# A change to a kernel

A Trainium2 kernel in Tile for eight cores. Each change is traced through the code before it is run; then its result is given, and at the end why.

## The inputs

From the reference program:

~~~python
kernel_name = 'mk_adj_ffn_d1_adj_r2_d6138a'
_drawn_inputs = setup_float32
def setup_float32(seed: int=0):
    np.random.seed(seed)
    _w = jnp.asarray
    def _rec_inputs():
        import jax
        import jax.numpy as jnp
        _gk = jax.random.key(0)
        x = -0.0005207 + 1.001 * jax.random.normal(jax.random.fold_in(_gk, 1), (4096, 128), jnp.float32)
        _w = (1.0 + jnp.arange(4096, dtype=jnp.float32)) ** (-0.5)
        _w = _w / _w.mean()
        _pij = jnp.clip(0.000976562 * _w[:, None] * _w[None, :], 0.0, 1.0)
        _a = jax.random.uniform(jax.random.fold_in(_gk, 2), (4096, 4096)) < _pij
        _a = jnp.logical_or(_a, jnp.swapaxes(_a, -1, -2))
        _a = jnp.logical_or(_a, jnp.eye(4096, dtype=bool))
        _af = _a.astype(jnp.float32)
        _af = _af * jax.random.uniform(jax.random.fold_in(_gk, 3), (4096, 4096), jnp.float32, 0.05, 2.05)
        adj = _af
        return (x, adj)
    x, adj = _rec_inputs()
    def _L0_gnn_setup():
        import jax, jax.numpy as jnp
        import numpy as np
        N = 4096
        D = 128
        CUTOFF = 1.0
        MU = 1.0
        SIGMA = 0.5
        def sensitivity(r, mu, sigma):
            return jnp.exp(-(1.0 / r - 1.0 / mu) ** 2 / (2.0 * sigma * sigma))
        key = jax.random.key(0)
        k_z, k_d, k_w = jax.random.split(key, 3)
        z = jax.random.normal(k_z, (N, D), dtype=jnp.float32)
        dist_matrix = jax.random.uniform(k_d, (N, N), dtype=jnp.float32) * 2.0 + 0.05
        W = jax.random.normal(k_w, (D, D), dtype=jnp.float32)
        B = jnp.zeros((D,), dtype=jnp.float32)
        return {'z': z, 'dist_matrix': dist_matrix, 'W': W, 'B': B}
    _L0_gnn_all = _L0_gnn_setup()
    _L0_gnn_in = {k: v for k, v in _L0_gnn_all.items() if k in ('W', 'B')}
    del _L0_gnn_all
    def _L0_ffn_setup():
        import jax, jax.numpy as jnp
        import numpy as np
        N_EXPERTS = 8
        TOP_K = 2
        key = jax.random.key(0)
        ks = jax.random.split(key, 5)
        B, T, C, E, H = (8, 1024, 128, 8, 341)
        scale = 1.0 / np.sqrt(C)
        return {'x': jax.random.normal(ks[0], (B, T, C), dtype=jnp.float32), 'router_w': jax.random.normal(ks[1], (E, C), dtype=jnp.float32) * scale, 'w1': jax.random.normal(ks[2], (E, H, C), dtype=jnp.float32) * scale, 'w2': jax.random.normal(ks[3], (E, C, H), dtype=jnp.float32) * (1.0 / np.sqrt(H)), 'w3': jax.random.normal(ks[4], (E, H, C), dtype=jnp.float32) * scale}
    _L0_ffn_all = _L0_ffn_setup()
    _L0_ffn_in = {k: v for k, v in _L0_ffn_all.items() if k in ('router_w', 'w1', 'w2', 'w3')}
    del _L0_ffn_all
    return {'x': x, 'adj': adj, 'L0_gnn_W': _L0_gnn_in['W'], 'L0_gnn_B': _L0_gnn_in['B'], 'L0_ffn_router_w': _L0_ffn_in['router_w'], 'L0_ffn_w1': _L0_ffn_in['w1'], 'L0_ffn_w2': _L0_ffn_in['w2'], 'L0_ffn_w3': _L0_ffn_in['w3']}
def setup_float32(seed=0):
    import zlib
    import numpy as np
    out = dict(_drawn_inputs(seed))
    spreads = {'L0_gnn_B': (0.0, 0.418)}
    factors = {}
    for name, (base, spread) in spreads.items():
        noise = np.random.default_rng([zlib.crc32(name.encode()), seed]).standard_normal(out[name].shape)
        drawn = base * np.exp(spread * noise) if base else spread * noise
        out[name] = jnp.asarray(drawn.astype(out[name].dtype))
    for name, factor in factors.items():
        out[name] = (out[name] * factor).astype(out[name].dtype)
    return out
def setup_inputs():
    return {k: jnp.asarray(v).astype(jnp.bfloat16) for k, v in setup_float32(0).items()}
~~~

## The kernel

This version passes the check below.

~~~python
import math
import concourse.bass as bass
from concourse import mybir
from concourse.kernels.custom_comms.operand import DstId, remote_transfer
from concourse.libnrt import PhysicalAddress, get_dma_mask_from_physical, logical_to_physical_core_id
from concourse.masks import make_identity
A = mybir.ActivationFunctionType
O = mybir.AluOpType
X = mybir.AxisListType.X
BF = mybir.dt.bfloat16
F16 = mybir.dt.float16
F32 = mybir.dt.float32
I16 = mybir.dt.int16
EG = mybir.EngineType
PSUM = bass.MemoryType.PSUM
GROUPS = [list(range(8))]
E, H, C = 8, 341, 128
HC = (128, 128, 85)
WSLOT = 2 * H + 3 * C
B0 = 1.0 / 18.03125
SUM = 8.5
LO_BITS = float(0x3D80)
BIG = 1152.0
BELOW1 = 1.0 - 2.0**-9
PE_SUM = (0, 1, 2)
SIGN = {0: 0, 1: 0, 2: 0, 5: 1024}
RT2 = math.sqrt(2.0)
GC = math.sqrt(math.pi) / 2
UNITS = [
    (0, 0, 512),
    (0, 512, 512),
    (0, 1024, 1024),
    (0, 2048, 2048),
    (1, 0, 2048),
    (1, 2048, 2048),
    (2, 0, 2048),
    (2, 2048, 2048),
    (3, 0, 2048),
    (3, 2048, 1024),
    (3, 3072, 1024),
]
NU = len(UNITS)
def input_shard_spec():
    m = ("core_a", "core_b", "hbm")
    return {
        "adj": (m, None),
        "x": (m, None),
        "L0_ffn_w1": (m, None, None),
        "L0_ffn_w2": (m, None, None),
        "L0_ffn_w3": (m, None, None),
    }
def kernel(tc, ins, outs):
    nc = tc.nc
    x, adj = ins["x"], ins["adj"]
    out = outs[0]
    V, S, G, T = nc.vector, nc.scalar, nc.gpsimd, nc.tensor
    with (
        tc.sbuf_pool(name="const", bufs=1) as cp,
        tc.sbuf_pool(name="adj", bufs=6) as ap,
        tc.sbuf_pool(name="work", bufs=3) as wp,
        tc.sbuf_pool(name="small", bufs=2) as sp,
        tc.tile_pool(name="psum", bufs=1, space=PSUM) as pp,
        tc.tile_pool(name="dram", bufs=1, space=bass.MemoryType.DRAM) as dp,
    ):
        def bank(nm, tag="t"):
            return pp.tile([128, 512], F32, name=nm, tag=tag, bufs={"t": 5, "acc": 2, "misc": 1}[tag])
        man = tc.manual_schedule(engines={EG.PE, EG.Activation, EG.DVE, EG.Pool})
        man.__enter__()
        xt = cp.tile([128, 4, C], BF, name="xt")
        adj4 = adj[:, :].rearrange("(p b) j -> b p j", b=4)
        rt = {}
        def load(u):
            b, c0, n = UNITS[u]
            rt[u] = ap.tile([128, n], BF, name=f"r{u}", tag="r")
            nc.sync.dma_start(out=rt[u][:], in_=adj4[b, :, c0 : c0 + n])
        load(0)
        nc.sync.dma_start(out=xt[:], in_=x[:, :].rearrange("(b p) f -> p b f", p=128))
        wg = cp.tile([128, C], BF, name="wg")
        S.dma_start(out=wg[:], in_=ins["L0_gnn_W"][:, :])
        bg = cp.tile([128, C], BF, name="bg")
        S.dma_start(out=bg[:], in_=ins["L0_gnn_B"][:].unsqueeze(0).to_broadcast([128, C]))
        w1 = cp.tile([128, 3, C], BF, name="w1")
        w3 = cp.tile([128, 3, C], BF, name="w3")
        w2 = cp.tile([128, H], BF, name="w2")
        rw = cp.tile([8, C], BF, name="rw")
        for u in range(1, 5):
            load(u)
        for wt, nm in ((w1, "L0_ffn_w1"), (w3, "L0_ffn_w3")):
            nc.sync.dma_start(out=wt[:, 0:2, :], in_=ins[nm][0, 0:256, :].rearrange("(k p) c -> p k c", p=128))
            nc.sync.dma_start(out=wt[0:85, 2, :], in_=ins[nm][0, 256:341, :])
        nc.sync.dma_start(out=w2[:], in_=ins["L0_ffn_w2"][0, :, :])
        nc.sync.dma_start(out=rw[:], in_=ins["L0_ffn_router_w"][:, :])
        load(5)
        xr = cp.tile([128, 4, C], BF, name="xr")
        nc.sync.dma_start(out=xr[:], in_=x[:, :].rearrange("(p b) f -> p b f", b=4))
        for u in range(6, NU):
            load(u)
        ident = cp.tile([128, 128], BF, name="ident")
        make_identity(nc, ident[:])
        identf = cp.tile([128, 128], F16, name="identf")
        G.tensor_copy(identf[:], ident[:])
        cen = cp.tile([128, 128], BF, name="cen")
        V.tensor_scalar(out=cen[:], in0=ident[:], scalar1=-1.0 / C, scalar2=None, op0=O.add)
        zeros = cp.tile([128, 512], BF, name="zeros")
        V.memset(zeros[:], 0.0)
        sumt = cp.tile([128, 1], F32, name="sumt")
        G.memset(sumt[:], SUM)
        identm = cp.tile([128, 128], BF, name="identm")
        V.tensor_scalar(out=identm[:], in0=ident[:], scalar1=-BIG / 2, scalar2=None, op0=O.mult)
        ident85 = cp.tile([128, 128], BF, name="ident85")
        V.tensor_scalar(out=ident85[:], in0=ident[:], scalar1=SUM, scalar2=None, op0=O.mult)
        mhalf = cp.tile([128, 4], F32, name="mhalf")
        G.memset(mhalf[:], -0.5)
        half = cp.tile([128, 8], F32, name="half")
        G.memset(half[:], 0.5)
        epst = cp.tile([128, 1], F32, name="epst")
        G.memset(epst[:], 1e-5)
        warm = cp.tile([128, 1], F32, name="warm")
        S.activation(warm[:], epst[:], A.Derivative_Erf)
        mine = cp.tile([128, 4, C], BF, name="mine")
        msg = cp.tile([128, 8, 4, C], BF, name="msg")
        wmine = cp.tile([128, WSLOT], BF, name="wmine")
        wall = cp.tile([128, 8, WSLOT], BF, name="wall")
        allo = cp.tile([128, 8, 4, C], BF, name="allo")
        G.memset(wmine[:, 2 * H + 2 * C :], 0.0)
        G.memset(allo[:].rearrange("p r b f -> p (r b f)").bitcast(F32), 0.0)
        ccm = tc.collective(replica_groups=GROUPS, shared_outs=[msg[:], wall[:], allo[:]], sems=4)
        cc = ccm.__enter__()
        mv = cp.tile([128, 4, 2], F32, name="mv")
        ve1 = cp.tile([128, 4], F32, name="ve1")
        rs1 = cp.tile([128, 4], F32, name="rs1")
        wc = cp.tile([128, C], BF, name="wc")
        xtT = cp.tile([128, 512], BF, name="xtT")
        mraw = cp.tile([128, 4, C], BF, name="mraw")
        def message():
            sts = [cp.tile([128, V.BN_STATS_DIM], F32, name=f"st{b}") for b in range(4)]
            for b in range(4):
                V.bn_stats(out=sts[b][:], in_=xt[:, b, :])
            for b in range(4):
                V.bn_aggr(out=mv[:, b, :], in_=sts[b][:])
            G.tensor_scalar(out=ve1[:], in0=mv[:, :, 1], scalar1=1.0, scalar2=1e-5, op0=O.mult, op1=O.add)
            G.tensor_tensor(out=rs1[:], in0=ve1[:], in1=mhalf[:], op=O.pow)
            warm_pe(3)
            wcp = bank("wcp", "misc")
            T.matmul(wcp[:, 0:C], cen[:], wg[:], start=True, stop=True)
            S.copy(wc[:], wcp[:, 0:C])
            xp = bank("xp")
            xpb = xp[:].bitcast(BF)[:, 0:512]
            for b in range(4):
                T.transpose(xpb[:, b * 128 : (b + 1) * 128], xt[:, b, :], ident[:])
            S.copy(xtT[:], xpb)
            warm_pe(2)
            mp = bank("mp")
            for b in range(4):
                T.matmul(mp[:, b * C : (b + 1) * C], xtT[:, b * 128 : (b + 1) * 128], wc[:], start=True, stop=True)
            return mp
        def message_act(mp):
            for b in range(4):
                S.activation(mraw[:, b, :], mp[:, b * C : (b + 1) * C], A.Copy, scale=rs1[:, b : b + 1])
        def message_out():
            V.tensor_tensor(
                out=mine[:], in0=mraw[:], in1=bg[:].unsqueeze(1).to_broadcast([128, 4, C]), op=O.add
            )
        y0s, ts, gs, ms, y1s = {}, {}, {}, {}, {}
        def st_t(u):
            st_y0(u)
            st_t2(u)
        def st_y0(u):
            b, c0, n = UNITS[u]
            r = rt[u]
            y0s[u] = wp.tile([128, n], BF, name=f"y0_{u}", tag="y0")
            V.tensor_scalar(
                out=y0s[u][:].bitcast(I16), in0=r[:].bitcast(I16), scalar1=LO_BITS, scalar2=-1.0, op0=O.max, op1=O.mult
            )
        def st_t2(u):
            b, c0, n = UNITS[u]
            ts[u] = wp.tile([128, n], F16, name=f"t_{u}", tag="t")
            V.tensor_tensor(out=ts[u][:], in0=rt[u][:], in1=y0s[u][:], op=O.mult)
        def warm_pe(k):
            for _ in range(k):
                w = bank("warm")
                T.matmul(w[:], zeros[:, 0:128], zeros[:], start=True, stop=True)
        def psplit(u):
            n = UNITS[u][2]
            return 0 if u == 2 else n if n < 2048 else 1536 if u == 8 else 1152 if u > 4 else 1024
        def st_g(u):
            n = UNITS[u][2]
            h = n // 2
            p = psplit(u)
            y1s[u] = wp.tile([128, n], F16, name=f"y1_{u}", tag="y1", bufs=4)
            if u in PE_SUM:
                gs[u] = ts[u]
                for c in range(p, n, 512):
                    q = slice(c, c + 512)
                    G.tensor_tensor(out=y1s[u][:, q], in0=ts[u][:, q], in1=y0s[u][:, q], op=O.mult)
                return
            gs[u] = wp.tile([128, n], F16, name=f"g_{u}", tag="g")
            h = n if u == NU - 1 else 1152 if 5 <= u <= 8 else h
            if u in (4, NU - 1):
                V.tensor_scalar(out=gs[u][:, 0:h], in0=ts[u][:, 0:h], scalar1=1.0, scalar2=SUM, op0=O.mult, op1=O.add)
            else:
                S.activation(gs[u][:, 0:h], ts[u][:, 0:h], A.Identity, bias=sumt[:])
            if h < n:
                G.tensor_scalar(out=gs[u][:, h:n], in0=ts[u][:, h:n], scalar1=1.0, scalar2=SUM, op0=O.mult, op1=O.add)
            if p < n:
                G.tensor_tensor(out=y1s[u][:, p:n], in0=gs[u][:, p:n], in1=y0s[u][:, p:n], op=O.mult)
        def st_y(u):
            n = UNITS[u][2]
            h = psplit(u)
            if h == 0:
                return
            V.tensor_tensor(out=y1s[u][:, 0:h], in0=gs[u][:, 0:h], in1=y0s[u][:, 0:h], op=O.mult)
        def st_sign(u):
            n = UNITS[u][2]
            ms[u] = wp.tile([128, n], BF, name=f"m_{u}", tag="m", bufs=4)
            k = SIGN.get(u, n)
            if k < n:
                S.activation(ms[u][:, k:], rt[u][:, k:], A.Sign, bias=-BELOW1)
        def st_m(u):
            k = SIGN.get(u, UNITS[u][2])
            if k:
                V.tensor_scalar(
                    out=ms[u][:, 0:k], in0=rt[u][:, 0:k], scalar1=1.0, scalar2=-BIG, op0=O.is_ge, op1=O.mult
                )
        wTs = {}
        def st_T(u, qs=None):
            b, c0, n = UNITS[u]
            for q in range(n // 512) if qs is None else qs:
                sgn = q * 512 >= SIGN.get(u, n)
                tp = bank(f"tp{u}_{q}")
                for j in range(4):
                    s = slice(q * 512 + j * 128, q * 512 + (j + 1) * 128)
                    d = tp[:, j * 128 : (j + 1) * 128]
                    T.matmul(d, y1s[u][:, s], identf[:], start=True, stop=False)
                    if u in PE_SUM:
                        T.matmul(d, y0s[u][:, s], ident85[:], start=False, stop=False)
                    T.matmul(d, ms[u][:, s], identm[:] if sgn else ident[:], start=False, stop=True)
                wT = cp.tile([128, 512], BF, name=f"wT{u}_{q}")
                S.activation(
                    wT[:], tp[:], A.Derivative_Erf, bias=RT2 * (B0 * BIG / 2 - 1.0) if sgn else -RT2, scale=-B0 * RT2
                )
                wTs[b, c0 // 512 + q] = wT
        def st_main(u, qs=None):
            b, c0, n = UNITS[u]
            for q in range(n // 512) if qs is None else qs:
                main(b, c0 // 512 + q)
        accs = {}
        def main(b, k):
            if k == 0:
                accs[b] = bank(f"acc{b}", "acc")
            for j in range(4):
                T.matmul(
                    accs[b][:, 0:C], wTs[b, k][:, j * 128 : (j + 1) * 128], msg[:, k, j, :],
                    start=k == 0 and j == 0, stop=k == 7 and j == 3,
                )
        x2 = cp.tile([128, 4, C], F32, name="x2")
        xn = cp.tile([128, 4, C], BF, name="xn")
        xT = cp.tile([128, 4, 128], BF, name="xT")
        lg = cp.tile([128, 4, 8], F32, name="lg")
        rwT = cp.tile([128, 8], BF, name="rwT")
        mv2, rs2 = {}, {}
        def ln2a_steps(b):
            V.scalar_tensor_tensor(
                out=x2[:, b, :], in0=accs[b][:, 0:C], scalar=GC, in1=xr[:, b, :], op0=O.mult, op1=O.add
            )
            yield
            st = sp.tile([128, V.BN_STATS_DIM], F32, tag="st")
            V.bn_stats(out=st[:], in_=x2[:, b, :])
            yield
            mv2[b] = cp.tile([128, 2], F32, name=f"mv2_{b}")
            V.bn_aggr(out=mv2[b][:], in_=st[:])
            ve = sp.tile([128, 1], F32, tag="ve")
            G.tensor_scalar(out=ve[:], in0=mv2[b][:, 1:2], scalar1=1.0, scalar2=1e-5, op0=O.mult, op1=O.add)
            rs2[b] = cp.tile([128, 1], F32, name=f"rs2_{b}")
            G.tensor_tensor(out=rs2[b][:], in0=ve[:], in1=mhalf[:, 0:1], op=O.pow)
        def ln2a(b):
            for _ in ln2a_steps(b):
                pass
        def ln2b(b):
            V.tensor_scalar(
                out=xn[:, b, :], in0=x2[:, b, :], scalar1=mv2[b][:, 0:1], scalar2=rs2[b][:], op0=O.subtract, op1=O.mult
            )
        def ln2b_act(b):
            nb = sp.tile([128, 1], F32, tag="nb")
            G.tensor_scalar(out=nb[:], in0=mv2[b][:, 0:1], scalar1=rs2[b][:], scalar2=-1.0, op0=O.mult, op1=O.mult)
            S.activation(xn[:, b, :], x2[:, b, :], A.Identity, bias=nb[:], scale=rs2[b][:])
        tbs = {}
        def tr(b, evac=True):
            tbs[b] = bank(f"xnT{b}", "misc")
            tbb = tbs[b][:].bitcast(BF)[:, 0:128]
            T.transpose(tbb, xn[:, b, :], ident[:])
            if evac:
                trc(b)
        def trc(b):
            S.copy(xT[:, b, :], tbs[b][:].bitcast(BF)[:, 0:128])
        def lgp(b):
            T.matmul(tbs[b][:, 256:264], xT[:, b, :], rwT[:], start=True, stop=True)
        def lgc(b):
            V.tensor_copy(lg[:, b, :], tbs[b][:, 256:264])
        gates = cp.tile([128, 4, 128], BF, name="gates")
        sh = [128, 2, 8]
        def gate(g):
            bs = slice(2 * g, 2 * g + 2)
            def t(nm, shape=sh):
                return cp.tile(shape, F32, name=f"{nm}_{g}")
            top, d, mk, ex, ge = t("top"), t("d"), t("mk"), t("ex"), t("ge")
            zs, ss, dn, rd = (t(nm, [128, 2]) for nm in ("zs", "ss", "dn", "rd"))
            z = t("z")
            for b in range(2):
                V.max(out=top[:, b, :], in_=lg[:, 2 * g + b, :])
                V.tensor_tensor(
                    out=d[:, b, :], in0=top[:, b, 0:1].to_broadcast([128, 8]), in1=lg[:, 2 * g + b, :], op=O.subtract
                )
                G.tensor_tensor(out=z[:, b, :], in0=d[:, b, :], in1=half[:], op=O.pow)
                yield
            V.tensor_tensor(out=mk[:], in0=lg[:, bs, :], in1=top[:, :, 1:2].to_broadcast(sh), op=O.is_ge)
            yield
            S.activation(ex[:], z[:], A.Derivative_Erf)
            yield
            V.tensor_tensor(out=ge[:], in0=ex[:], in1=mk[:], op=O.mult)
            V.tensor_reduce(out=zs[:], in_=ex[:], axis=X, op=O.add)
            yield
            V.tensor_reduce(out=ss[:], in_=ge[:], axis=X, op=O.add)
            yield
            V.scalar_tensor_tensor(out=dn[:], in0=zs[:], scalar=1e-9, in1=ss[:], op0=O.mult, op1=O.add)
            yield
            V.reciprocal(rd[:], dn[:])
            yield
            V.tensor_tensor(out=gates[:, bs, 0:E], in0=ge[:], in1=rd[:].unsqueeze(2).to_broadcast(sh), op=O.mult)
        def gate_pool(g):
            bs = slice(2 * g, 2 * g + 2)
            def t(nm, shape=sh):
                return cp.tile(shape, F32, name=f"{nm}_{g}")
            top, d, mk, ex, ge = t("top"), t("d"), t("mk"), t("ex"), t("ge")
            th, num, den, rec = t("th"), t("num"), t("den"), t("rec")
            zs, ss, ze, dn, rd = (t(nm, [128, 2]) for nm in ("zs", "ss", "ze", "dn", "rd"))
            V.max(out=top[:, 0, :], in_=lg[:, 2 * g, :])
            yield
            V.max(out=top[:, 1, :], in_=lg[:, 2 * g + 1, :])
            V.tensor_tensor(out=d[:], in0=lg[:, bs, :], in1=top[:, :, 0:1].to_broadcast(sh), op=O.subtract)
            V.tensor_tensor(out=mk[:], in0=lg[:, bs, :], in1=top[:, :, 1:2].to_broadcast(sh), op=O.is_ge)
            S.activation(th[:], d[:], A.Tanh, scale=0.5)
            G.tensor_scalar(out=den[:], in0=th[:], scalar1=-1.0, scalar2=1.0, op0=O.mult, op1=O.add)
            G.tensor_scalar(out=num[:], in0=th[:], scalar1=1.0, scalar2=1.0, op0=O.mult, op1=O.add)
            yield
            V.reciprocal(rec[:], den[:])
            G.tensor_tensor(out=ex[:], in0=num[:], in1=rec[:], op=O.mult)
            G.tensor_tensor(out=ge[:], in0=ex[:], in1=mk[:], op=O.mult)
            yield
            V.tensor_reduce(out=zs[:], in_=ex[:], axis=X, op=O.add)
            V.tensor_reduce(out=ss[:], in_=ge[:], axis=X, op=O.add)
            G.tensor_scalar(out=ze[:], in0=zs[:], scalar1=1e-9, scalar2=0.0, op0=O.mult, op1=O.add)
            G.tensor_tensor(out=dn[:], in0=ze[:], in1=ss[:], op=O.add)
            yield
            V.reciprocal(rd[:], dn[:])
            V.tensor_tensor(out=gates[:, bs, 0:E], in0=ge[:], in1=rd[:].unsqueeze(2).to_broadcast(sh), op=O.mult)
        fin = cp.tile([128, 4, C], BF, name="fin")
        XG, H1, H3, SL, HH, Y = {}, {}, {}, {}, {}, {}
        def xtg(g):
            return xT[:, 2 * g : 2 * g + 2, :].rearrange("p b f -> p (b f)")
        gbs = {}
        def gate_dma(g, eng):
            tp = bank(f"gt{g}")
            for b in range(2):
                T.matmul(
                    tp[:, b * 128 : (b + 1) * 128], gates[:, 2 * g + b, :], ident[:], start=True, stop=True
                )
            gT = cp.tile([E, 256], BF, name=f"gT{g}")
            (S.copy if eng is S else V.tensor_copy)(gT[:], tp[0:E, 0:256])
            for q in range(1, 4):
                gbs[g, q] = cp.tile([128, 2, 256], BF, name=f"gb{g}_{q}")
                for e in range(2):
                    r = 2 * q + e
                    nc.sync.dma_start(
                        out=gbs[g, q][:, e, :], in_=gT[r : r + 1, :].unsqueeze(1).to_broadcast([1, 128, 256])
                    )
        GS = {}
        def xg_tile(g, q):
            XG[g, q] = wp.tile([128, 2, 256], BF, name=f"xg{g}_{q}", tag="xg", bufs=5)
            return XG[g, q]
        def xg_dma(g, q, eng):
            xg = xg_tile(g, q)
            for e in range(2):
                eng.tensor_tensor(out=xg[:, e, :], in0=gbs[g, q][:, e, :], in1=xtg(g), op=O.mult)
        def gate_pe(g, q):
            gp = bank(f"gp{g}_{q}", "misc")
            for e in range(2):
                for b in range(2):
                    o = (e * 2 + b) * 128
                    T.matmul(
                        gp[:, o : o + 128],
                        gates[:, 2 * g + b, 2 * q + e : 2 * q + e + 1].to_broadcast([128, 128]),
                        ident[:], start=True, stop=True,
                    )
            GS[g, q] = gp
        def xg_pe(g, q):
            V.tensor_tensor(
                out=xg_tile(g, q)[:], in0=GS[g, q][:].rearrange("p (e t) -> p e t", e=2),
                in1=xtg(g).unsqueeze(1).to_broadcast([128, 2, 256]), op=O.mult,
            )
        def m_h1_pe(g, i):
            q, k = divmod(i, 3)
            n, o = HC[k], k * 128
            h1 = bank(f"h1_{g}_{i}")
            for e in range(2):
                T.matmul(
                    h1[0:n, e * 256 : (e + 1) * 256], wall[:, 2 * q + e, o : o + n], xtg(g), start=True, stop=True
                )
            H1[g, i] = h1
        def m_h1(g, i):
            m_h1_pe(g, i)
            m_h1_act(g, i)
        def m_h1_act(g, i):
            n = HC[i % 3]
            h1 = H1[g, i]
            s = wp.tile([128, 512], BF, name=f"s_{g}_{i}", tag="s", bufs=5)
            S.activation(s[0:n, :], h1[0:n, :], A.Silu)
            SL[g, i] = s
        def m_h3(g, i):
            q, k = divmod(i, 3)
            n, o = HC[k], H + k * 128
            h3 = bank(f"h3_{g}_{i}")
            for e in range(2):
                T.matmul(
                    h3[0:n, e * 256 : (e + 1) * 256], wall[:, 2 * q + e, o : o + n], XG[g, q][:, e, :],
                    start=True, stop=True,
                )
            H3[g, i] = h3
        def m_mul(g, i):
            n = HC[i % 3]
            h3 = H3[g, i]
            h = wp.tile([128, 512], BF, name=f"h_{g}_{i}", tag="h", bufs=6)
            w = 256 if (g, i) == (1, 11) else 512
            for c in range(0, 512, w):
                V.tensor_tensor(
                    out=h[0:n, c : c + w], in0=h3[0:n, c : c + w], in1=SL[g, i][0:n, c : c + w], op=O.mult
                )
            HH[g, i] = h
        def m_w2(g, i):
            q, k = divmod(i, 3)
            n = HC[k]
            if i == 0:
                Y[g] = bank(f"y{g}", "acc")
            for e in range(2):
                for b in range(2):
                    T.matmul(
                        Y[g][:, b * C : (b + 1) * C], HH[g, i][0:n, e * 256 + b * 128 : e * 256 + (b + 1) * 128],
                        wall[0:n, 2 * q + e, 2 * H + k * C : 2 * H + (k + 1) * C],
                        start=i == 0 and e == 0 and b == 0, stop=i == 11 and e == 1, skip_group_check=True,
                    )
        def m_out(g):
            bs = slice(2 * g, 2 * g + 2)
            V.tensor_tensor(
                out=fin[:, bs, :], in0=Y[g][:, 0:256].rearrange("p (b f) -> p b f", b=2), in1=x2[:, bs, :], op=O.add
            )
        def m_out_pool(g):
            bs = slice(2 * g, 2 * g + 2)
            ys = cp.tile([128, 2, C], F32, name=f"ys{g}")
            S.copy(ys[:], Y[g][:, 0:256].rearrange("p (b f) -> p b f", b=2))
            G.tensor_tensor(out=fin[:, bs, :], in0=ys[:], in1=x2[:, bs, :], op=O.add)
        def weights():
            for wt, o in ((w1, 0), (w3, H)):
                tp = bank("wtp")
                tpb = tp[:].bitcast(BF)
                for k, n in enumerate(HC):
                    T.transpose(tpb[:, k * 128 : k * 128 + n], wt[0:n, k, :], ident[0:n, 0:n])
                S.copy(wmine[:, o : o + H], tpb[:, 0:H])
            yield
            tp = bank("wtp2")
            tpb = tp[:].bitcast(BF)[:, 0:384].rearrange("p (k c) -> p k c", k=3)
            for k, n in enumerate(HC):
                T.transpose(tpb[0:n, k, :], w2[:, k * 128 : k * 128 + n], ident[:])
            w2o = wmine[:, 2 * H :].rearrange("p (k c) -> p k c", k=3)
            S.copy(w2o[:, 0:2, :], tpb[:, 0:2, :])
            S.copy(w2o[0:85, 2, :], tpb[0:85, 2, :])
            rp = bank("rp", "misc")
            rpb = rp[:].bitcast(BF)[:, 0:8]
            T.transpose(rpb, rw[:], ident[0:8, 0:8])
            S.copy(rwT[:], rpb)
        def bcast(dst, src, sem):
            inc = cc.remote_dma_broadcast_einops(dst, src, remote_sem=sem, repeat="R p f -> S p R f")
            cc.wait_inc(sem, inc, acquire=[dst])
        def to_rank0(b0, nb, sem):
            for arm in tc.SwitchCoreId([EG.Pool], n=256):
                first = arm.logical - arm.logical % 8
                phys = [logical_to_physical_core_id(first + r, arm.node_id_4, trn_type="TRN2") for r in range(8)]
                rank = phys.index(arm.pa.phys)
                masks = [get_dma_mask_from_physical(p, phys[0]) for p in phys]
                if rank == 0:
                    cc.wait_inc(sem, sum(m.bit_count() for m in masks[1:]), acquire=[allo[:, 1:8, b0 : b0 + nb, :]])
                else:
                    to = PhysicalAddress.from_phys(phys[0])
                    cc.remote_dma_fused(
                        [
                            remote_transfer(
                                dst_ids=[DstId(rid=to.rid, pnc=to.pnc)], dma_engine_mask=masks[rank],
                                remote_sem=sem.sem, src=fin[:, b0 : b0 + nb, :], dst=allo[:, rank, b0 : b0 + nb, :],
                            )
                        ]
                    )
        outv = out[:, :].rearrange("(c p b) f -> p c b f", p=128, b=4)
        def store(b0, nb, eng):
            bs = slice(b0, b0 + nb)
            nc.sync.dma_start(out=outv[:, 0, bs, :], in_=fin[:, bs, :])
            nc.sync.dma_start(out=outv[:, 1:4, bs, :], in_=allo[:, 1:4, bs, :])
            eng.dma_start(out=outv[:, 4:8, bs, :], in_=allo[:, 4:8, bs, :])
        st_t(0)
        st_g(0)
        mp = message()
        st_sign(0)
        st_sign(1)
        st_t(1)
        st_y(0)
        warm_pe(1)
        st_g(1)
        st_y0(2)
        message_act(mp)
        st_T(0)
        warm_pe(2)
        st_t2(2)
        st_sign(2)
        st_g(2)
        st_y(1)
        message_out()
        bcast(msg[:].rearrange("p r b f -> p r (b f)"), mine[:].rearrange("p b f -> p (b f)"), cc.sems[0])
        st_T(1)
        warm_pe(3)
        gA = gate(0)
        for u in range(3, NU):
            if u != 5:
                st_y0(u)
            if u in (7, 9):
                next(l2)
            if u == 6:
                st_m(5)
                st_t2(u)
            st_y(u - 1)
            if u in (7, 9):
                next(l2, None)
            st_sign(u)
            if u != 6:
                st_t2(u)
            if u == 10:
                lgc(1)
                next(gA)
            if u == 4:
                st_y0(5)
            st_g(u)
            if u != 5:
                st_m(u)
            if u == 9:
                st_main(7, (0, 1))
                st_T(8, (0, 1))
                lgc(0)
                ln2b(1)
                tr(1)
                next(gA)
                st_T(8, (2, 3))
                st_main(7, (2,))
                lgp(1)
                st_main(7, (3,))
            elif 6 <= u < 9:
                st_main(u - 2, (0, 1))
                st_T(u - 1)
                st_main(u - 2, (2, 3))
            elif u == 4:
                st_T(3, (0, 1))
                next(wts, None)
                st_T(3, (2, 3))
            else:
                st_T(u - 1)
            if u == 10:
                G.memset(gates[:].rearrange("p b e -> p (b e)").bitcast(F32), 0.0)
                st_y(NU - 1)
                next(gA)
                next(gA)
                st_main(NU - 3, (0, 1))
                st_T(NU - 1)
            if u == 3:
                wts = weights()
                next(wts)
            if u == 4:
                bcast(wall[:], wmine[:], cc.sems[1])
            for v in {4: (0, 1, 2), 6: (), 7: (), 8: (), 9: (), 10: ()}.get(u, (u - 2,) if u > 4 else ()):
                st_main(v)
            if u == 6:
                l2 = ln2a_steps(0)
                next(l2)
            if u == 7:
                ln2b(0)
                tr(0)
            if u == 8:
                lgp(0)
                l2 = ln2a_steps(1)
                next(l2)
        for _ in gA:
            pass
        for i in range(3):
            m_h1(0, i)
        gate_dma(0, V)
        gate_pe(0, 0)
        st_main(NU - 3, (2, 3))
        st_main(NU - 2)
        xg_pe(0, 0)
        ln2a(2)
        m_h3(0, 0)
        m_h3(0, 1)
        st_main(NU - 1)
        gB = gate_pool(1)
        l3 = ln2a_steps(3)
        steps = [(g, i) for g in range(2) for i in range(12)]
        for n, (g, i) in enumerate(steps):
            if n == 11:
                xg_pe(1, 0)
            if n == 6:
                lgc(3)
                next(gB)
            if n in (7, 8):
                next(gB)
            if n == 9:
                for _ in gB:
                    pass
            m_mul(g, i)
            if n == 1:
                ln2b_act(2)
                xg_dma(0, 1, V)
                next(l3)
            if n == 2:
                next(l3)
                xg_dma(0, 2, G)
                next(l3, None)
            if n == 4:
                ln2b(3)
                xg_dma(0, 3, G)
            if n == 5:
                lgc(2)
                next(gB)
            if n == 13:
                m_out(0)
                xg_dma(1, 1, V)
            if n == 12:
                xg_dma(1, 2, G)
                xg_dma(1, 3, G)
            if 0 < n < 18 and n not in (2, 5, 6, 11, 14):
                m_h3(*steps[n + 1])
            if n in (17, 19, 20):
                m_h3(*steps[n + 2])
            if n == 10:
                gate_pe(1, 0)
                gate_dma(1, S)
            if n == 5:
                m_h1_pe(*steps[8])
                m_w2(*steps[4])
                tr(3)
                m_h1_act(*steps[8])
            elif n + 3 < 24:
                m_h1(*steps[n + 3])
            if n == 18:
                m_h3(*steps[n + 2])
            if n == 20:
                m_w2(*steps[n - 2])
                m_h3(*steps[n + 3])
            if n == 2:
                m_h3(*steps[3])
            if n >= 1 and n not in (5, 19):
                m_w2(*steps[n - 1])
            if n in (5, 11, 14):
                m_h3(*steps[n + 1])
            if n == 2:
                tr(2)
            if n == 4:
                lgp(2)
            if n == 5:
                m_h3(*steps[7])
                lgp(3)
            if n == 13:
                to_rank0(0, 2, cc.sems[2])
                store(0, 2, nc.sync)
        m_w2(1, 11)
        m_out(1)
        to_rank0(2, 2, cc.sems[3])
        store(2, 2, S)
        man.__exit__(None, None, None)
        ccm.__exit__(None, None, None)
~~~

## The check

Each version is built for the chip and then run in the instruction-level simulator with its race detector on. The run must end, and the outputs must be finite and agree with the reference within bounds. A version can fail by a data race, a semaphore race, a deadlock, NaN or inf, wrong values, a read of memory that it has not written, or a refusal by the build. The simulator fills memory that was never written with NaN and refuses most reads of bytes that still belong to an earlier tile. Tile gives a tile its slot at its first write; tiles of one tag take their slots in the order in which the code first writes them, while other ready work may be reordered; a deadlock over slots is found when the kernel is built.

## Change 1, to the kernel above

~~~diff
--- before.py
+++ after.py
@@ -379,9 +379,13 @@
             XG[g, q] = wp.tile([128, 2, 256], BF, name=f"xg{g}_{q}", tag="xg", bufs=5)
             return XG[g, q]
         def xg_dma(g, q, eng):
+            for _ in xg_dma_steps(g, q, eng):
+                pass
+        def xg_dma_steps(g, q, eng):
             xg = xg_tile(g, q)
             for e in range(2):
                 eng.tensor_tensor(out=xg[:, e, :], in0=gbs[g, q][:, e, :], in1=xtg(g), op=O.mult)
+                yield
         def gate_pe(g, q):
             gp = bank(f"gp{g}_{q}", "misc")
             for e in range(2):
@@ -612,10 +616,13 @@
         for n, (g, i) in enumerate(steps):
             if n == 11:
                 xg_pe(1, 0)
+            if n == 4:
+                lgc(2)
+            if n == 5:
+                next(gB)
             if n == 6:
                 lgc(3)
-                next(gB)
-            if n in (7, 8):
+            if n in (6, 7, 8):
                 next(gB)
             if n == 9:
                 for _ in gB:
@@ -623,18 +630,16 @@
             m_mul(g, i)
             if n == 1:
                 ln2b_act(2)
-                xg_dma(0, 1, V)
                 next(l3)
-            if n == 2:
+                xg1 = xg_dma_steps(0, 1, V)
+                next(xg1)
                 next(l3)
+                next(xg1)
+                next(l3, None)
                 xg_dma(0, 2, G)
-                next(l3, None)
-            if n == 4:
+                xg_dma(0, 3, G)
+            if n == 3:
                 ln2b(3)
-                xg_dma(0, 3, G)
-            if n == 5:
-                lgc(2)
-                next(gB)
             if n == 13:
                 m_out(0)
                 xg_dma(1, 1, V)
@@ -648,11 +653,11 @@
             if n == 10:
                 gate_pe(1, 0)
                 gate_dma(1, S)
-            if n == 5:
-                m_h1_pe(*steps[8])
-                m_w2(*steps[4])
+            if n == 4:
+                m_h1_pe(*steps[7])
+                m_w2(*steps[3])
                 tr(3)
-                m_h1_act(*steps[8])
+                m_h1_act(*steps[7])
             elif n + 3 < 24:
                 m_h1(*steps[n + 3])
             if n == 18:
@@ -662,13 +667,13 @@
                 m_h3(*steps[n + 3])
             if n == 2:
                 m_h3(*steps[3])
-            if n >= 1 and n not in (5, 19):
+            if n >= 1 and n not in (4, 19):
                 m_w2(*steps[n - 1])
             if n in (5, 11, 14):
                 m_h3(*steps[n + 1])
             if n == 2:
                 tr(2)
-            if n == 4:
+            if n == 3:
                 lgp(2)
             if n == 5:
                 m_h3(*steps[7])
~~~

### Trace

1. The diff, in its order.
- `xg_dma` now drains a new generator `xg_dma_steps`, which yields after each of its two multiplies (tag `xg`, 5 slots).
- `lgc(2)` goes from after `m_mul` at n=5 to the top of n=4. The first `next(gB)` goes to the top of n=5. The `next` of n=6 is folded into `n in (6, 7, 8)`. These touch `lg`, `top` and the `misc` bank.
- The `l3` steps and `xg_dma` (0,1), (0,2), (0,3) gather at n=1, with (0,1) interleaved with `l3`. `ln2b(3)` goes from n=4 to n=3.
- The group `m_h1_pe`, `m_w2`, `tr(3)`, `m_h1_act` goes from n=5 (steps 8 and 4) to n=4 (steps 7 and 3). This touches tags `t`, `misc`, `s`.
- The exclusion on `m_w2` goes from 5 to 4.
- `lgp(2)` goes from n=4 to n=3.

2. Generator counts. `xg1` is advanced twice. The first `next` makes the tile and multiplies e=0. The second multiplies e=1 and stops at its last `yield`, with nothing left to emit. The plain `xg_dma` runs both trips. `l3` gets `next`, `next`, `next(l3, None)`: the scaled add into `x2[:, 3]`, then `bn_stats`, then `bn_aggr` with the two Pool operations and the end. No bare `next` meets StopIteration, and both halves of `xg0_1` are written.

3. Does `gB` still see its inputs? The trips are: n=5 `V.max` of `lg[2]`; n=6 `lgc(3)`, then `V.max` of `lg[3]`, `d`, `mk`, tanh; n=7 the reciprocal; n=8 the sums; n=9 the rest. `gate_pool` has four yields, so four `next` calls at 5, 6, 7, 8 and the loop at 9 finish it. `lgc(2)` at n=4 precedes the first maximum and `lgc(3)` directly precedes the second. `gates` is complete before `gate_pe(1, 0)` at n=10.

4. Chunk coverage of the matmul helpers.
- `m_h1`: n=0..3 give steps 3..6, n=4 gives 7 in the special branch, n=5 falls to `elif n + 3 < 24` and gives 8.
- `m_w2`: n=3 gives 2, n=4 gives 3 in the branch, n=5 now passes `n not in (4, 19)` and gives 4, n=6 gives 5.
- `m_h3`: n=3 gives 4, n=4 gives 5, n=5 gives 6 and then 7, n=7 gives 8; none of these lines changed.
Nothing is lost or doubled, and the start and stop flags at i=0 and i=11 are untouched.

5. The `misc` tag has one bank. The order of tiles is `gp0_0`, `xnT2` (n=2), `xnT3` (n=4), `gp1_0` (n=10). Could `tr(3)` take the bank while `xnT2` still has a reader to come? The accesses to `xnT2` are the transpose and `trc(2)` at n=2, `lgp(2)` at the end of n=3, and `lgc(2)` at the top of n=4. All are written before `tr(3)` in n=4, so the release of `xnT2` names an earlier instruction. For `xnT3`, `lgp(3)` is at n=5 and `lgc(3)` at n=6, well before n=10. The float32 matmul at columns 256:264 comes after the transpose into the low bytes and does not accumulate, so a cleared `has_written` bit costs nothing.

6. Can the fixed queues form a cycle around that bank? The queues in code order are:
- TensorE: n=3 `h3_4`, `h1_6`, w2(2), `lgp(2)`; n=4 `h3_5`, `h1_7`, w2(3), transpose 3; n=5 `h1_8`, w2(4), `h3_6`, `h3_7`, `lgp(3)`.
- VectorE: mul 3, `ln2b(3)`, `lgc(2)`, mul 4, `V.max`, mul 5, `lgc(3)`.
- ScalarE: act 5, `trc(2)`, act 6, `trc(3)`, act 7, act 8.

`lgc(2)` waits for `lgp(2)`, which waits for `trc(2)` and, by queue order, w2(2); that needs mul 2. Transpose 3 needs `xn[3]` from `ln2b(3)` and the bank from `lgc(2)`, both ahead of mul 4. w2(3) ahead of it needs mul 3. Every edge points back in the code.

7. Tag `t` has five banks, and `lgc(2)` now stands before mul 4. Could a bank needed ahead of `lgp(2)` depend on mul 4? The sequence of tiles is `h1_4`, `h1_5`, `h3_3`, `h3_4`, `h1_6`, `h3_5`, `h1_7`, `h1_8`, `h3_6`, `h3_7`, `h1_9`. Taking each fifth predecessor: `h1_6` follows `h3_2`, freed by mul 2. `h3_5` follows `h1_4` (act 4), and `h1_7` follows `h1_5` (act 5). `h1_8` follows `h3_3` (mul 3), `h3_6` follows `h3_4` (mul 4, whose `lgc(2)` gate needs only `lgp(2)`, already issued). `h3_7` follows `h1_6` (act 6). `h1_9` follows `h3_5` (mul 5). Act 7 stands behind `trc(3)`, but no tile before transpose 3 needs `h1_7` freed. No cycle.

8. SBUF rotation. `s_7` follows `s_2`, freed by mul 2; `s_8` follows `s_3`, freed by mul 3. `h` has six slots and w2 stays one step behind. The `xg` first writes remain `xg0_0`, `0_1`, `0_2`, `0_3`, `1_0`, so five slots hold them without reuse; the `1_2` write at n=12 follows the last reader of `xg0_0`, `m_h3(0,2)` at n=1.

9. Pool order at n=1: `nb`, then `ve` and `rs2_3`, then the multiplies for q=2 and q=3. Would `rs2_3` be stuck behind a DMA wait? On Pool it precedes both multiplies, though the `bn_aggr` it needs stands on VectorE behind the (0,1) multiplies, which wait on `gbs` too. Those wait on `gbs`, filled by sync-queue transfers from `gT0`, which was written before the loop. `ln2b(3)` at n=3 thus reads written `mv2_3`, `rs2_3` and `x2[:, 3]`. Pool operands are all SBUF, as the Trainium skill's PSUM page demands.

10. Data flow in the moved VectorE block: `x2[:, 3]` reads `accs[3]`, finished by `st_main(NU - 1)` before the loop. `bn_stats` and `bn_aggr` are now separated only by one multiply; the Trainium skill's VectorE page warns that same-engine program order does not make a read-after-write safe, but these are Tile tiles and the dependency tracking puts in the semaphores; the manual schedule fixes only order.

11. Weighing: the change reorders the same arithmetic, with no new space or semaphores. The riskiest new access is `tr(3)` at n=4 into the single `misc` bank; the line `lgc(2)` under `if n == 4:` at the top of the same trip closes it, after `lgp(2)` at n=3. The forecast is a pass.

Verdict before the run: it passes the check (chance of passing: 91 in 100).

### Result

The version passed the check.

## Why change 1 passed

A near version deadlocked:

~~~text
concourse.bass_interp.DeadlockException: Deadlock detected!
Tile xnT3_1091 (needed by I-1092, InstMatmult from kernel.py::291) is waiting for a slot of tag 'misc' of pool 'psum' (bufs=1); all of that tag's slots are held by xnT2_1061.
If the tiles on a line above must be live at the same time, raise bufs= for their tag or give some of them another tag.
Core 0, ins I-1093, InstTensorCopy from kernel.py::295 deadlocked waiting for instruction I-1092, InstMatmult from kernel.py::291 to complete in instruction I-1093
Core 0, ins I-1095, InstActivation from kernel.py::421 deadlocked waiting for instruction I-1093, InstTensorCopy from kernel.py::295 to start in instruction I-1095
[cut]
~~~

From that version to this one:

~~~diff
--- before.py
+++ after.py
@@ -617,6 +617,7 @@
             if n == 11:
                 xg_pe(1, 0)
+            if n == 4:
+                lgc(2)
             if n == 5:
-                lgc(2)
                 next(gB)
             if n == 6:
@@ -673,5 +674,5 @@
             if n == 2:
                 tr(2)
-            if n == 4:
+            if n == 3:
                 lgp(2)
             if n == 5:
~~~

The place that could break is the single `misc` bank: `bufs={"t": 5, "acc": 2, "misc": 1}`. `xnT2` keeps it until `lgc(2)` has read columns 256:264, and `tr(3)`, now at n=4, needs it for `xnT3`.

In this version `lgp(2)` stands at the end of n=3 and `lgc(2)` at the top of n=4. Both are therefore written before `tr(3)`, and the bank's release waits for nothing behind the transpose.

The near version had `lgp(2)` under `if n == 4:`, below the branch with `tr(3)`, and `lgc(2)` at n=5. TensorE is under `manual_schedule`, so I-1092, the transpose of `tr(3)`, which is the first write of `xnT3`, stood ahead of `lgp(2)` on the same queue. It waited for the slot held by `xnT2_1061`, and `xnT2` could not be released before `lgp(2)` had run. That is the message's "waiting for a slot of tag 'misc'". I-1093, likely the copy in `trc(3)`, and I-1095, likely the Silu of `m_h1_act`, wait behind it.

The rule comes from the message and the code: with one buffer, every use of the old tile must be able to run before the new tile's first write. The passing kernel was protected because `tr(3)` stood at n=5, after `lgp(2)` at n=4 and `lgc(2)` early in n=5. Moving only one of the two lines is not run.

The trace in hindsight. Steps 5 and 6 decided it: they place `lgp(2)` and `lgc(2)` before `tr(3)`, and the near version's deadlock shows what `lgp(2)` behind the transpose does; whether `lgc(2)` also had to move is not separated.

Step 8 is false in "w2 stays one step behind": `n not in (4, 19)` skips n=19, and n=20 issues `m_w2(*steps[n - 2])`, step 18, before step 19. For that stretch it is two behind, which six `h` slots still hold.

The pass settles the doubts about slot cycles in steps 6 and 7 and about the `xg` and `s` slots for the build and simulator; it says nothing about a chip. No step rested on left-out lines.

To carry over. When a transpose into a one-buffer PSUM tag is moved earlier on a fixed queue, check that every remaining write and read of the tile then in that bank, here `lgp(2)` and `lgc(2)`, can still run before it.
